# A change to a kernel

A Trainium2 kernel in raw Bass. Each change is traced through the code before it is run; then its result is given, and at the end why.

## The inputs

From the reference program:

~~~python
kernel_name = 'mk_decoder_preln_d1_seqx_r8_d90bc3'
~~~

The reference program's inputs, by name, type and shape:

~~~text
x: float32 [64, 64, 128]
ctx_1024: float32 [64, 64, 128]
L0_attn_W_DQ: float32 [128, 32]
L0_attn_b_DQ: float32 [32]
L0_attn_W_UQ: float32 [32, 1024]
L0_attn_b_UQ: float32 [1024]
L0_attn_W_DKV: float32 [128, 32]
L0_attn_b_DKV: float32 [32]
L0_attn_W_UK: float32 [32, 1024]
L0_attn_b_UK: float32 [1024]
L0_attn_W_UV: float32 [32, 1024]
L0_attn_b_UV: float32 [1024]
L0_attn_W_QR: float32 [32, 256]
L0_attn_b_QR: float32 [256]
L0_attn_W_KR: float32 [128, 32]
L0_attn_b_KR: float32 [32]
L0_attn_W_O: float32 [1024, 128]
L0_attn_b_O: float32 [128]
L0_xattn_Wg: float32 [128, 8]
L0_xattn_bg: float32 [8]
L0_xattn_W1: float32 [8, 128, 512]
L0_xattn_b1: float32 [8, 512]
L0_xattn_W2: float32 [8, 512, 128]
L0_xattn_b2: float32 [8, 128]
L0_ffn_gate_w: float32 [32, 128]
L0_ffn_gate_bias: float32 [32]
L0_ffn_w_gate: float32 [32, 64, 128]
L0_ffn_w_up: float32 [32, 64, 128]
L0_ffn_w_down: float32 [32, 128, 64]
L0_ffn_sh_gate: float32 [128, 128]
L0_ffn_sh_up: float32 [128, 128]
L0_ffn_sh_down: float32 [128, 128]
~~~

## The kernel

This version passes the check below. Parts that the changes do not touch are left out, as marked.

~~~python
import math
from contextlib import ExitStack
import concourse.bass as bass
from concourse import mybir
F32 = mybir.dt.float32
F32R = mybir.dt.float32r
U32 = mybir.dt.uint32
I32 = mybir.dt.int32
ALU = mybir.AluOpType
ACT = mybir.ActivationFunctionType
AX = mybir.AxisListType
ds = bass.ds
P = 128
T, D = 4096, 128
NT = T // P
ST = 512
NS = T // ST
TPS = ST // P
S = 64
SPT = P // S
H, DK, DC, DR = 8, 128, 32, 32
QR = DC + 1
KV = DC + DR
HP = H // 2
KR = S + QR
E1, F1 = 8, 512
FB = F1 // P
NC1 = E1 * FB
NBK = (2 * T + E1 * (ST - 1)) // ST
NCB = NBK * FB
E2, I2 = 32, 64
NP2 = E2 // 2
NC2 = NP2 + 1
GR, GE, TOPG = 8, 4, 4
NG = NC2 // 4 * 3 + 1
NP = 6
RAWS = 8
TURN = {28: (0,), 29: (1,), 30: (2,), 31: (3,), 32: (4,), 33: (5, 6), 34: (7, 8), 35: (9,), 36: (10,), 37: (11, 12)}
# ... lines 39 to 45 stand in the diff
HALVED = NBK - FULLS
HALF_TO = HALF_FROM + 2 * HALVED - 1
def width(b):
    return HALF if HALF_FROM <= b < HALF_TO and (b - HALF_FROM) % 2 == 0 else ST
SCALE2 = 2.5
EPS = 1e-5
HEAD = dict(xn=((-12, 0), (-11, 1), (-9, 2), (-9, 3)), xT=((-7, 0),), xh=((-6, 0),), xl=((-6, 0),), kv=((-5, 0),),
            cq=((-5, 0),), kvS=((-4, 0),), cqS=((-3, 0),), kvlo=((-4, 0),),
# ... lines 54 to 59 stand in the diff
NV = NT - 3
NQ = 4
CTX = dict(turn=(-6, -4, -3, -2), copy=(-4, -3, -2, -1), product=(-3, -2, -1, 0), read=(-2, -1, 0, 1), back=(1, 2))
PARTS = ((0, 4), (4, 8), (8, 16), (16, 32))
def head_steps(n, names):
    return [(name, (n - offset) // TPS, part) for name in names for offset, part in HEAD[name]
            if (n - offset) % TPS == 0 and 0 <= (n - offset) // TPS < NS]
SM_SCALE = 1.0 / math.sqrt(DK + DR)
HUGE = 1e30
LAG1, NB1, WB, XB, BB = 4, 6, 3, 3, 6
LAG2, RB2, CB2, TB2 = 5, 4, 11, 8
FAST, GROWN = 3, (8, 10)
SPLIT, HB2, HALVES = 2, 4, range(5, 17)
BEHIND, EARLY = 8, 5
SC = 4
BG = 2
NBG = NP2 // BG
SLOTS = dict(cmbA=-3, cmbB=-3, paggr=-2, prstd=-2, pnb=0, pxn=1, pxT_ps=3, pxT=3, fxl=4, lg=6, lgS=6, back=7, sc=8, rt_a=9,
             rt_b=10, rt_c=11, rt_d=12, c_ps=19, cT=19, accS=13, tp=14, x2=14)
FIRST = dict(cmbA=4, cmbB=4, paggr=4, pnb=5, pxn=6, pxT_ps=8, pxT=8, fxl=9, lg=10, lgS=10, back=11, sc=11, rt_a=12, rt_b=13,
             rt_c=14, rt_d=15, c_ps=19, cT=19)
def steps_at(i, p):
    steps = [(name, 1) for name, s in FIRST.items() if divmod(s, NC2) == (i, p)]
    return steps + [(name, j) for name, s in SLOTS.items() if name not in ("accS", "tp", "x2")
                    for j in [i + 1 - s // NC2] if s % NC2 == p and 2 <= j < NS]
def weighted_at():
    steps, done = {}, 0
    for n in range(NS * NC2):
        left = NS * NC2 - 1 - n
        last = max(1, done, n + 1 - min(BEHIND, left))
        steps[n], done = range(done, last), last
    assert done == NS * NC2
    return steps
def down_at():
    steps = {n: [] for n in range(NS * NC2 + LAG2)}
    for n, some in weighted_at().items():
        for m in some:
            steps[n + FAST + sum(m >= at for at in GROWN)].append(m)
    assert FAST + len(GROWN) == LAG2
    return steps
def halved_at():
    steps, k = {}, 0
    for n, some in weighted_at().items():
        here = [m for m in some if m % NC2 in HALVES and 1 <= m // NC2 < NS - 1]
        steps[n + SPLIT] = [(m, k + i) for i, m in enumerate(here)]
        k += len(here)
    return steps
class Chain:
    def __init__(self, eng, sem, per=0):
        self.eng, self.sem, self.per, self.base, self.k = eng, sem, per, 0, 0
    def round(self, j):
        self.base, self.k = j * self.per, 0
    def done(self, ins):
        self.k += 1
        ins.then_inc(self.sem, 1)
        self.eng.wait_ge(self.sem, self.base + self.k)
    def end(self):
        assert self.k == self.per, (self.k, self.per)
def decoder_kernel(nc, x, ctx_in, W_DQ, b_DQ, W_UQ, b_UQ, W_DKV, b_DKV, W_UK, b_UK, W_UV, b_UV, W_QR, b_QR,
                   W_KR, b_KR, W_O, b_O, Wg, bg, W1, b1, W2, b2, gate_w, gate_bias, w_gate, w_up, w_down,
                   sh_gate, sh_up, sh_down, out):
    def tiles(ap):
        return ap.rearrange("b s d -> (b s) d").rearrange("(t p) d -> p t d", p=P)
    def row(ap):
        return ap.rearrange("(o n) -> o n", o=1)
    def col(ap):
        return ap.rearrange("(n o) -> n o", o=1)
    x_v, out_v, ctx_v = tiles(x), tiles(out), tiles(ctx_in)
    xs = nc.dram_tensor("x_sorted", ((NBK + SPARE) * ST, D), F32, kind="Internal").ap()
    ys = nc.dram_tensor("y_sorted", ((NBK + SPARE) * ST, D), F32, kind="Internal").ap()
    cs = nc.dram_tensor("c_rows", (NS, E2, ST), F32, kind="Internal").ap()
    xs_v, ys_v = (z.rearrange("(b p t) d -> b p t d", p=P, t=TPS) for z in (xs, ys))
    with ExitStack() as stack:
        def allocator(st):
            return lambda name, shape, dt=F32: st.enter_context(nc.sbuf_tensor(name, shape, dt))
        sb = allocator(stack)
        bank = [stack.enter_context(nc.psum_tensor(f"bank{i}", [P, 512], F32)) for i in range(4)]
        score_banks = stack.enter_context(nc.psum_tensor("score_banks", [P, 2, 512], F32))
        bank += [score_banks[:, i, :] for i in range(2)]
        pair_banks = stack.enter_context(nc.psum_tensor("pair_banks", [P, 2, 512], F32))
# ... lines 140 to 145 left out
        before = sb("before", [P, GR, GR])
# ... lines 147 to 242 left out
        fxh, fxl = (a(n, [P, 2 * ST], F32R) for n in ("fxh", "fxl"))
        cT = a("cT", [P, P])
        lgS = a("lgS", [P, P])
# ... lines 246 to 317 left out
        F = {n: sem("f2_" + n) for n in (
            "up gate act rc t th tl dn accS tp x2 cmb1 cmb bst pstat prstd pnb pxn pxT_ps fxh xT fxl lg lgS back sc cw c_ps cT "
# ... lines 320 to 467 left out
        def _(pool):
# ... lines 469 to 480 left out
            ch.done(pool.memset(wdq_f[:, S + DC:KR], 0.0))
            biases = [(bkv[r * KV:r * KV + DC, :], col(b_DKV)) for r in range(2)]
            biases += [(bkv[r * KV + DC:(r + 1) * KV, :], col(b_KR)) for r in range(2)]
            biases += [(bq[r * S:r * S + DC, :], col(b_DQ)) for r in range(2)]
            for dst, src in biases:
                pool.dma_start(dst, src).then_inc(s_bias, 16)
            def rstd1(part):
                pool.wait_ge(s_stat, part + 1)
                t = slice(*PARTS[part])
                pool.tensor_tensor(mv1[:, t, 1], mv1[:, t, 1], mhalf[:, t], ALU.pow).then_inc(s_pow, 1)
            rstd1(0)
            rstd1(1)
            pool.wait_ge(s_split, 16 * 4)
            split(wdqh[:, :], wdql[:, :], wdq_f[:, :])
            split(wkvh[:, :], wkvl[:, :], wkv_f[:, :]).then_inc(s_gsplit, 1)
            pool.memset(ones_r[:, :], 1.0).then_inc(s_consts, 1)
            rstd1(2)
            pool.memset(meps[:, :], EPS)
            pool.memset(one[:, :], 1.0)
            pool.memset(vf[:, :, :, :, :], 0.0).then_inc(s_zeros, 1)
            pool.memset(wraw[:, WB - 1, 0, :], 0.0).then_inc(s_zeros, 1)
            pool.iota(rev[:, :], pattern=[[-1, E1]], base=E1, channel_multiplier=0,
                      allow_small_or_imprecise_dtypes=True).then_inc(s_consts, 1)
            ch.done(pool.memset(before[:, :, :], 1.0))
            pool.affine_select(out=before[:, :, :], in_=before[:, :, :], compare_op=ALU.is_gt, fill=0.0,
                               base=0, pattern=[[1, GR], [-1, GR]], channel_multiplier=0).then_inc(s_consts, 1)
            pool.iota(thr[:, :], pattern=[[ST, E1]], base=0, channel_multiplier=0,
                      allow_small_or_imprecise_dtypes=True).then_inc(s_consts, 1)
            pool.iota(blk[:, :], pattern=[[1, NBK + 1]], base=0, channel_multiplier=0,
                      allow_small_or_imprecise_dtypes=True)
            pool.iota(mine[:, :], pattern=[[1, 1]], base=0, channel_multiplier=1,
                      allow_small_or_imprecise_dtypes=True).then_inc(s_consts, 1)
            pool.memset(onesM[:, :], 1.0).then_inc(s_consts, 1)
            ch.done(pool.memset(tri[:, :], 1.0))
            pool.affine_select(out=tri[:, :], in_=tri[:, :], compare_op=ALU.is_gt, fill=0.0, base=0,
                               pattern=[[1, P]], channel_multiplier=-1).then_inc(s_consts, 1)
            def normalise_p(n):
                pool.wait_ge(A["rden"], n + 1)
                at = sm[:, n % NP, :].rearrange("p (h t) -> p h t", h=H)
                pool.tensor_tensor(at, at, rden[:, n % NP, :, :].to_broadcast([P, H, S]), ALU.mult)\
                    .then_inc(A["p"], 1)
            def rstd_pair(m):
                pool.wait_ge(A["eps"], m // 2 + 1)
                at = mva[:, (m - 1) % 8:(m - 1) % 8 + 2, 1]
                pool.tensor_tensor(at, at, mhalf[:, 0:2], ALU.pow).then_inc(A["rstd"], 1)
            def scatter(m):
                pool.wait_ge(A["xs"], m + 1)
                if m == 0:
                    pool.wait_ge(s_pos, 1)
                    pool.wait_ge(s_zero, 32)
                for c in range(2):
                    pool.indirect_dma_start(out=xs, out_offset=bass.IndirectOffsetOnAxis(ap=posi[:, m, c:c + 1], axis=0),
                                            in_=xsb[:, m % SC, :], in_offset=None).then_inc(s_sc[m % SC], 16)
            def router1_positions():
                pool.wait_ge(s_cnt, 1)
                pool.wait_ge(s_base, 1)
                ch.done(pool.tensor_tensor(pa[:, :, :], pa[:, :, :], nbase[:, :].unsqueeze(2).to_broadcast([P, E1, NT]),
                                           ALU.add))
                for c, chosen in enumerate((pick, pick2)):
                    ch.done(pool.tensor_tensor(chosen[:, :, :], pa[:, :, :].rearrange("p e t -> p t e"),
                                               chosen[:, :, :], ALU.mult))
                    ch.done(pool.tensor_tensor(fold[:, :, :], chosen[:, :, 0:4], chosen[:, :, 4:8], ALU.add))
                    ch.done(pool.tensor_tensor(fold[:, :, 0:2], fold[:, :, 0:2], fold[:, :, 2:4], ALU.add))
                    ch.done(pool.tensor_tensor(posf[:, :, c:c + 1], fold[:, :, 0:1], fold[:, :, 1:2], ALU.add))
                pool.tensor_copy(posi[:, :, :], posf[:, :, :]).then_inc(s_pos, 1)
            def add_out_bias(m):
                pool.wait_ge(A["xn"], m + 1)
                xr = x_all[:, m * TPS:(m + 1) * TPS, :]
                pool.tensor_tensor(xr, xr, obb[:, :].unsqueeze(1).to_broadcast([P, TPS, D]), ALU.add).then_inc(A["xo"], 1)
            rstd1(3)
            for n in range(NT + TAIL):
                m = n - LAG["norm"]
                if 0 <= m < NV:
                    normalise_p(m)
                if n == 4:
                    pool.wait_ge(s_N, 2)
                if 4 <= n < 4 + PB:
                    add_out_bias(n - 4)
                if n == 7:
                    router1_positions()
# ... lines 561 to 567 stand in the diff
                    scatter(e + 1)
            def w_high(b, part):
                if part == 0:
                    pool.wait_ge(s_w[b % WB], 48 * (b // WB + 1))
                if part == 0:
                    pool.wait_ge(B["up"], FB * (b - 1))
                if part == 1:
                    pool.wait_ge(B["dn"], FB * (b - 1))
                pool.tensor_scalar((W1h, W2h)[part][:, b % 2, :], wraw[:, b % WB, part, :], 1.0, 0.0, ALU.mult,
                                   ALU.add).then_inc(B[("w1h", "w2h")[part]], 1)
            def w2_low(b):
                pool.wait_ge(B["w2h"], b + 1)
                pool.tensor_tensor(W2l[:, b % 2, :], wraw[:, b % WB, 1, :], W2h[:, b % 2, :].bitcast(F32),
                                   ALU.subtract).then_inc(B["w2l"], 1)
            def w1_low(b):
                pool.wait_ge(B["w1h"], b + 1)
                pool.tensor_tensor(W1l[:, b % 2, :], wraw[:, b % WB, 0, :], W1h[:, b % 2, :].bitcast(F32),
                                   ALU.subtract).then_inc(B["w1l"], 1)
            def stored(count):
                pool.wait_ge(s_y[0], 16 * ((count + 1) // 2))
                pool.wait_ge(s_y[1], 16 * (count // 2))
            def gather(j, t):
                if t == 0 and j == 0:
                    stored(HALF_TO)
                if t == 0 and j == 2:
                    stored(NBK)
                if j >= 2 and t == 0:
                    pool.wait_ge(F["cmb"], TPS + 2 * (j - 2))
                for c in range(2):
                    pool.indirect_dma_start(
                        out=yg[:, j % 2, t, c, :], out_offset=None, in_=ys,
                        in_offset=bass.IndirectOffsetOnAxis(ap=posi[:, j * TPS + t, c:c + 1], axis=0))\
                        .then_inc(s_yg0[t] if j == 0 else s_yg[j % 2][t // 2], 16)
            def rstd(j):
                pool.wait_ge(F["pstat"], j + 1)
                pool.tensor_tensor(mvp[:, :, 1], mvp[:, :, 1], meps[:, :], ALU.add).then_inc(F["prstd"], 1)
                pool.wait_ge(F["prstd"], 2 * j + 1)
                pool.tensor_tensor(mvp[:, :, 1], mvp[:, :, 1], mhalf[:, 0:TPS], ALU.pow).then_inc(F["prstd"], 1)
            def combine(j, h):
                pool.wait_ge(s_yg[j % 2][h], 64 * ((j + 1) // 2))
                t = slice(j * TPS + 2 * h, j * TPS + 2 * h + 2)
                for c in range(2):
                    for u in (2 * h, 2 * h + 1):
                        ch.done(pool.tensor_scalar(yg[:, j % 2, u, c, :], yg[:, j % 2, u, c, :],
                                                   wts[:, j * TPS + u, c:c + 1], 0.0, ALU.mult, ALU.add))
                    ins = pool.tensor_tensor(x_all[:, t, :], x_all[:, t, :], yg[:, j % 2, 2 * h:2 * h + 2, c, :], ALU.add)
                    if c == 0:
                        ch.done(ins)
                ins.then_inc(F["cmb"], 1)
            for b in range(2, NBK):
                w_high(b, 0)
                w1_low(b)
                if 0 <= b - FIRST_AT["gather"] < 2:
                    gather(0, b - FIRST_AT["gather"])
                if b == FIRST_AT["gather"] + 2:
                    gather(0, 3)
                w_high(b, 1)
                w2_low(b)
                if b == FIRST_AT["gather"] + 1:
                    gather(0, 2)
                if b == FIRST_AT["rstd"]:
                    rstd(0)
            pool.wait_ge(s_eb, 2)
            first_stores = [pool.value_load(needed[0:1, k:k + 1], min_val=16 * (E1 // 2), max_val=16 * ((NBK + 1 - k) // 2))
                            for k in range(2)]
            for k in range(2):
                pool.wait_ge(s_y[k], first_stores[k])
                pool.tensor_tensor(turn[:, k:k + 1], mhalf[:, 0:1], mhalf[:, 0:1], ALU.mult)
            for t in range(TPS):
                gather(1, t)
            for h in range(2):
                combine(1, h)
            rstd(1)
            for i in range(NS):
                for p in range(NC2):
                    for name, j in steps_at(i, p):
                        if name == "prstd":
                            rstd(j)
                    if i + 2 < NS and p % 2 == 0 and p < 8:
                        gather(i + 2, p // 2)
# ... lines 648 to 650 left out
        def _(act):
# ... lines 652 to 805 left out
            def normalise(j):
                act.wait_ge(F["pnb"], j + 1)
                act.wait_ge(F["pxT_ps"], j)
# ... lines 809 to 812 left out
            def prep_x(j):
                act.wait_ge(F["pxT_ps"], j + 1)
                copy(fxh[:, (j % 2) * ST:(j % 2 + 1) * ST], prep_bank(j)[:, :]).then_inc(F["fxh"], 1)
                if j >= 1:
                    copy(xTt[:, :], bank[7][:, :]).then_inc(F["xT"], 1)
            def prep_lg(j):
                act.wait_ge(F["lg"], j + 1)
                copy(lgS[:, :], prep_bank(j)[:, 0:P]).then_inc(F["lgS"], 1)
            def prep_sc(j):
                act.wait_ge(F["back"], j + 1)
                act.activation(scores[:, :, :], prep_bank(j)[:, P:P + TPS * E2].rearrange("p (t e) -> p t e", t=TPS),
                               ACT.Sigmoid).then_inc(F["sc"], 1)
# ... lines 825 to 829 left out
            for n in range(NCB + LAG1):
# ... lines 831 to 835 left out
                for name, prep in (("pxT", prep_x), ("lgS", prep_lg), ("sc", prep_sc)):
                    if (b, c) == FIRST_AT[name]:
# ... lines 838 to 871 left out
            for i in range(NS):
                for p in range(NC2):
# ... lines 874 to 876 left out
                    for name, j in steps_at(i, p):
                        if name == "pxn":
                            normalise(j)
                        if name == "pxT":
                            prep_x(j)
                        if name == "lgS":
                            prep_lg(j)
                        if name == "sc":
# ... lines 885 to 893 left out
        def _(dve):
# ... lines 895 to 1080 left out
            def needed_ranks():
# ... lines 1082 to 1086 left out
            def needed_pieces():
# ... lines 1088 to 1092 left out
            def needed_slots():
# ... lines 1094 to 1275 left out
            def low_x(j):
                dve.wait_ge(F["fxh"], j + 1)
                dve.wait_ge(F["xT"], j + 1)
                at = slice((j % 2) * ST, (j % 2 + 1) * ST)
                tt(fxl[:, at], prep_bank(j)[:, :], fxh[:, at].bitcast(F32), ALU.subtract).then_inc(F["fxl"], 1)
# ... lines 1281 to 1283 left out
                tt(xr, xr, bank[7][:, :].rearrange("p (t d) -> p t d", t=TPS), ALU.add).then_inc(F["x2"], 1)
            def route_groups(j):
                dve.wait_ge(F["sc"], j + 1)
                pc.done(tt(sb_s[:, :, :], scores[:, :, :], gbias[:, :].unsqueeze(1).to_broadcast([P, TPS, E2]), ALU.add))
                v = sb_s[:, :, :].rearrange("p t (g e) -> p (t g) e", e=GE)
                tt(pairs[:, :, 0:3], v[:, :, 0:3], v[:, :, 1:4], ALU.add)
                tt(pairs[:, :, 3:5], v[:, :, 0:2], v[:, :, 2:4], ALU.add)
                pc.done(tt(pairs[:, :, 5:6], v[:, :, 0:1], v[:, :, 3:4], ALU.add))
                pc.done(dve.tensor_reduce(gsc[:, :, :].rearrange("p t g -> p (t g)"), pairs[:, :, :], AX.X, ALU.max))
            def route_rank(j):
                for t in range(TPS):
                    ins = dve.max(gtop[:, t, :], gsc[:, t, :])
                pc.done(ins)
                pc.done(dve.memset(gtop[:, :, TOPG:8], HUGE))
                apart(dve)
                for t in range(TPS):
                    ins = dve.match_replace(grep[:, t, :], gtop[:, t, :], gsc[:, t, :], -HUGE)
                pc.done(ins)
                pc.done(tt(grep[:, :, :], grep[:, :, :], gsc[:, :, :], ALU.not_equal))
                pc.done(tt(msk[:, :, :].rearrange("p t (g e) -> p (t g) e", e=GE),
                           sb_s[:, :, :].rearrange("p t (g e) -> p (t g) e", e=GE),
                           grep[:, :, :].rearrange("p t g -> p (t g)").unsqueeze(2).to_broadcast([P, TPS * GR, GE]),
                           ALU.mult))
            def route_experts(j):
                apart(dve)
                for t in range(TPS):
                    ins = dve.max(top8[:, t, :], msk[:, t, :])
                pc.done(ins)
                apart(dve)
                for t in range(TPS):
                    ins = dve.match_replace(rep[:, t, :], top8[:, t, :], msk[:, t, :], -HUGE)
                pc.done(ins)
            def route_weights(j):
                pc.done(tt(rep[:, :, :], rep[:, :, :], msk[:, :, :], ALU.not_equal))
                pc.done(tt(rep[:, :, :], rep[:, :, :], scores[:, :, :], ALU.mult))
                pc.done(dve.tensor_reduce(csum[:, :, :], rep[:, :, :], AX.X, ALU.add))
                pc.done(ts(csum[:, :, :], csum[:, :, :], 1e-20, None, ALU.add))
                pc.done(dve.reciprocal(csum[:, :, :], csum[:, :, :]))
                if j >= 1:
                    dve.wait_ge(F["c_ps"], j)
                dve.scalar_tensor_tensor(cw[:, :, :], rep[:, :, :], SCALE2,
                                         csum[:, :, :].to_broadcast([P, TPS, E2]), ALU.mult, ALU.mult)\
                    .then_inc(F["cw"], 1)
            prep = dict(cmbA=lambda j: row_statistics(j, 0), cmbB=lambda j: row_statistics(j, 1), paggr=aggregate, pnb=negated_mean,
                        fxl=low_x, rt_a=route_groups, rt_b=route_rank, rt_c=route_experts, rt_d=route_weights)
            def gated(n):
                dve.wait_ge(F["act"], n + 1)
                dve.wait_ge(F["up"], n + 1)
                if n >= CB2:
                    dve.wait_ge(F["t"], n - CB2 + 1)
                tt(rc_s[:, n % CB2, :], r_s[:, n % RB2, :], bank[3 + n % 3][:, :], ALU.mult).then_inc(F["rc"], 1)
            def weighted(n):
                i, p = n // NC2, n % NC2
                if n >= TB2:
                    dve.wait_ge(F["dn"], n - TB2 + 1)
                dve.wait_ge(F["rc"], n + 1)
                if p == 0:
                    dve.tensor_copy(t_s[:, n % TB2, :], rc_s[:, n % CB2, :]).then_inc(F["t"], 1)
                    return
                if (p - 1) % BG == 0:
                    g = (p - 1) // BG
                    dve.wait_ge(s_bc[g % 4], 32 * (i * NBG // 4 + g // 4 + 1))
                tt(t_s[:, n % TB2, :], rc_s[:, n % CB2, :], bcb[:, p - 1, :], ALU.mult).then_inc(F["t"], 1)
            def combine_first(t):
                dve.wait_ge(s_yg0[t], 32)
                for c in range(2):
                    if c == 1:
                        dve.wait_ge(F["cmb1"], t + 1)
                    xr = x_all[:, t, :]
                    dve.scalar_tensor_tensor(xr, yg[:, 0, t, c, :], wts[:, t, c:c + 1], xr, ALU.mult, ALU.add)\
                        .then_inc(F[("cmb1", "cmb")[c]], 1)
                dve.wait_ge(F["cmb"], t + 1)
                dve.bn_stats(st6p[:, t, :], x_all[:, t, :]).then_inc(F["bst"], 1)
                dve.wait_ge(F["bst"], t + 1)
                ins = dve.bn_aggr(mvp[:, t, :], st6p[:, t, :])
                if t == TPS - 1:
                    ins.then_inc(F["pstat"], 1)
            def normalise_first():
                negated_mean(0)
                for t in range(TPS):
                    ins = ts(xnp[:, t, :], x_all[:, t, :], mvp[:, t, 0:1], mvp[:, t, 1:2], ALU.subtract, ALU.mult)
                ins.then_inc(F["pxn"], 1)
            def features_first():
                dve.wait_ge(F["pxT_ps"], 1)
                dve.tensor_copy(xTt[:, :], prep_bank(0)[:, :]).then_inc(F["xT"], 1)
# ... lines 1369 to 1386 stand in the diff
                    continue
                if c == 2 and b + 1 < NBK:
                    sorted_low(b + 1)
                dve.wait_ge(B["r"], n + 1)
                at = slice(0, width(b))
                tt(h1l[:, n % NB1, at], gate_bank1(n)[:, at], h1h[:, n % NB1, at].bitcast(F32), ALU.subtract)\
                    .then_inc(B["hl"], 1)
                first_supertile(b, c)
            route_rank(0)
            route_experts(0)
            gated(0)
            route_weights(0)
            for n in range(1, 3):
                gated(n)
            def low_t(m, k):
                dve.wait_ge(F["th"], k + 1)
                if k >= HB2:
                    dve.wait_ge(F["dn"], halves[k - HB2] + 1)
                tt(t_l[:, k % HB2, :], t_s[:, m % TB2, :], t_h[:, k % HB2, :].bitcast(F32), ALU.subtract)\
                    .then_inc(F["tl"], 1)
            steps, halved = weighted_at(), halved_at()
            halves = [m for some in halved.values() for m, _ in some]
            for i in range(NS):
                for p in range(NC2):
                    n = i * NC2 + p
                    here = [(name, j) for name, j in steps_at(i, p) if name in prep]
                    for name, j in here:
                        if i == 0 or not name.startswith("rt_"):
                            prep[name](j)
                    if n >= 3:
                        gated(n)
                    if n == 5:
                        dve.wait_ge(s_y[0], 16 * ((NBK + 1) // 2))
                        dve.wait_ge(s_y[1], 16 * (NBK // 2))
                    for m in steps[n]:
                        weighted(m)
                    for name, j in here:
                        if i >= 1 and name.startswith("rt_"):
                            prep[name](j)
                    for m, k in halved.get(n, ()):
                        low_t(m, k)
                    if i >= 1 and p == SLOTS["x2"]:
                        residual(i - 1)
            residual(NS - 1)
        @block.tensor
        def _(pe):
            mm = pe.matmul
            def transpose(dst, src):
                n = src.shape[0]
                return pe.transpose(dst, src, ident[0:n, 0:n])
            def unread(where, count):
                for _ in range(count):
                    mm(where[:, 0:P], ident[:, :], ident[:, :], start=True, stop=True)
            pe.wait_ge(s_ident, 1)
            unread(bank[6], 5)
            pe.wait_ge(s_heads, 16 * 6)
            for n, w in enumerate((wq_a, wk_a, wv_a)):
                for h in range(H):
                    ins = transpose(bank[3 + n][:, h * QR:(h + 1) * QR], w[:, h, :])
                ins.then_inc(s_hps, 1)
            unread(bank[6], 2)
            pe.wait_ge(s_hqk, 2)
            for h in range(H):
                for r in range(2):
                    mm(bank[3][r * S:r * S + DC, h * S:(h + 1) * S], hk[:, h, :], hq[:, h, :], start=True, stop=True)
            pe.wait_ge(s_rope, 16 * 2)
            for h in range(H):
                for r in range(2):
                    mm(bank[3][r * S + DC:(r + 1) * S, h * S:(h + 1) * S], wqr_a[:, h, :], ident[0:QR, 0:S],
                       start=True, stop=True)
            for h in range(H):
                j, k = h // HP, h % HP
                ins = mm(bank[4][j * S:(j + 1) * S, k:k + 1], hq[:, h, :], hkb[:, h, :], start=True, stop=True)
            ins.then_inc(s_gps, 1)
            unread(bank[6], 3)
            def spread_rows():
                pe.wait_ge(s_consts, 3)
                pe.wait_ge(s_small, N_SMALL)
                for at, r in ((64, gbrow), (48, brow)):
                    mm(bank[0][:, at:at + r.shape[1]], ones_r[:, :], r[:, :], start=True, stop=True)
# ... lines 1467 to 1635 left out
            def to_features(b):
# ... lines 1637 to 1641 left out
                if b == FIRST_AT["pxT_ps"][0] + 1:
# ... lines 1643 to 1646 left out
            for n in range(-LEAD, NT + TAIL):
# ... lines 1648 to 1664 left out
                if n in CTX["back"]:
                    logits_back(CTX["back"].index(n))
# ... lines 1667 to 1722 left out
            def up_product(i, p):
                n, w = i * NC2 + p, weights_of(p)
                at = slice((i % 2) * ST, (i % 2 + 1) * ST)
                xh_, xl_ = fxh[:, at], fxl[:, at]
# ... lines 1727 to 1738 left out
            def prep_x(j):
# ... lines 1740 to 1744 left out
                ins.then_inc(F["pxT_ps"], 1)
            def prep_logits(j):
# ... lines 1747 to 1751 left out
                ins.then_inc(F["lg"], 1)
            def prep_back(j):
                pe.wait_ge(F["lgS"], j + 1)
                transpose(prep_bank(j)[:, P:2 * P], lgS[:, :]).then_inc(F["back"], 1)
# ... lines 1756 to 1762 left out
            for n in range(NCB + LAG1):
# ... lines 1764 to 1772 left out
                for name, prep in (("pxT_ps", prep_x), ("lg", prep_logits), ("back", prep_back)):
                    if (b, c) == FIRST_AT[name]:
                        prep(0)
            def down_product(n):
                j, p = n // NC2, n % NC2
                pe.wait_ge(F["t"], n + 1)
                if n == 0:
                    pe.wait_ge(F["sc"], 1)
# ... lines 1781 to 1792 left out
            def to_tokens(j):
# ... lines 1794 to 1796 left out
                if j + 2 < NS:
                    pe.wait_ge(F["sc"], j + 3)
# ... lines 1799 to 1808 left out
            for i in range(NS):
                for p in range(NC2):
# ... lines 1811 to 1813 left out
                    for name, j in steps_at(i, p):
                        if name == "pxT_ps":
                            prep_x(j)
                        if name == "lg":
                            prep_logits(j)
                        if name == "back":
# ... lines 1820 to 1849 left out
~~~

## The check

Each version is built for the chip and then run in the instruction-level simulator with its race detector on. The run must end, and the outputs must be finite and agree with the reference within bounds. A version can fail by a data race, a semaphore race, a deadlock, NaN or inf, wrong values, a read of memory that it has not written, or a refusal by the build. The simulator fills memory that was never written with NaN and refuses most reads of bytes that still belong to an earlier tile.

## Change 1, to the kernel above

~~~diff
--- before.py
+++ after.py
@@ -39,7 +39,7 @@
 FB2 = (2, 3, 1, 2, 3, 1, 4, 5, 2, 4, 1, 2, 3)
 FIRST_W = {20: (0, 0), 21: (0, 1), 22: (1, 0), 23: (1, 1)}
 FIRST_AT = dict(gather=17, cmb=((18, 1), (18, 3), (19, 1), (19, 3)), rstd=20, pxn=(20, 1), pxT_ps=(21, 0), pxT=(21, 0),
-                lg=(22, 0), lgS=(22, 1), back=(22, 2), sc=(22, 3), rt_a=(23, 0))
+                lg=(22, 0), lgS=(22, 1), back=(22, 2), sc=(23, 0), rt_a=(23, 0))
 HALF = ST // 2
 FULLS, HALF_FROM = 16, 2
 SPARE = FULLS // 2
@@ -54,6 +54,7 @@
             keys=((-3, 0), (-3, 1), (-2, 2), (-2, 3)), kst=((-2, 0), (-2, 1), (-1, 2), (-1, 3)), v=((0, 0),), vh=((1, 0),))
 LAG = dict(exp=1, sum=2, norm=3, pT=4, u=5, out=6, rstd=7, xs=8, scatter=9)
 LATE = NT - 8
+SINGLE = LATE - 2
 LEAD = 12
 TAIL = 10
 PB = 4
@@ -561,7 +562,9 @@
                 o, e = n - LAG["rstd"], n - LAG["scatter"]
                 if 0 <= o < LATE and o % 2 == 1:
                     rstd_pair(o)
-                if 0 <= e < NT and e % 2 == 0:
+                if 0 <= e < SINGLE:
+                    scatter(e)
+                if SINGLE <= e < NT and e % 2 == 0:
                     scatter(e)
                     if LATE <= e + 3 < NT:
                         rstd_pair(e + 3)
@@ -1369,18 +1372,18 @@
             def first_supertile(b, c):
                 if (b, c) in FIRST_AT["cmb"]:
                     combine_first(FIRST_AT["cmb"].index((b, c)))
-                for at, piece in (((15, 1), needed_ranks), ((16, 1), needed_pieces), ((17, 1), needed_slots)):
+                for at, piece in (((9, 1), needed_ranks), ((11, 1), needed_pieces), ((13, 1), needed_slots)):
                     if (b, c) == at:
                         piece()
                 if (b, c) == FIRST_AT["pxn"]:
                     normalise_first()
-                if (b, c) == FIRST_AT["pxT"]:
-                    features_first()
-                    low_x(0)
             for n in range(NCB + LAG1 + 1):
                 b, c = n // FB, n % FB
                 if c == 0 and 0 <= b - 2 < NBK:
                     y_out(b - 2)
+                if (b, c) == FIRST_AT["pxT"]:
+                    features_first()
+                    low_x(0)
                 if (b, c) == FIRST_AT["rt_a"]:
                     route_groups(0)
                 if n >= NCB:
~~~

### Trace

1. The hunks, in order.
 - `FIRST_AT["sc"]` goes from (22, 3) to (23, 0). This touches `scores`, `prep_bank(0)` and F["sc"].
 - `SINGLE = LATE - 2` is new: NT = 32, LATE = 24, so SINGLE = 22.
 - Pool's scatter loop issues one tile per trip for e < 22, and pairs from 22. It touches `xsb`, `posi`, `xs` and `s_sc`.
 - `needed_ranks`, `needed_pieces` and `needed_slots` go from blocks 15, 16, 17 to 9, 11, 13.
 - `features_first()` and `low_x(0)` go from the end of DVE trip (21, 0) to its start, after `y_out`. They touch `xTt`, `fxl`, `fxh` and `prep_bank(0)`.

2. Constants. NBK = (8192 + 8*511)//512 = 12280//512 = 23, FB = 4, NCB = 92. (23, 0) is therefore n = 92. ACT runs `range(NCB + LAG1)`, 0..95, so the trip exists. Lines 831 to 835, ahead of the `FIRST_AT` match, are left out; the printed lines show no skip there.

3. Can `sc` at n = 92 make a cycle? `prep_sc(0)` waits for `F["back"]` 1, which PE gives in trip (22, 2), n = 90. DVE reaches `route_groups(0)` at n = 92 and waits `F["sc"], 1`. That DVE trip has issued `y_out(21)` before it, and h1l up to n = 91. ACT's `prep_sc` names only PE's product. PE's trip 90 precedes all of this, so the chain is PE 90, ACT 92, DVE 92, with no edge back in the printed code.

4. Could PE overwrite `prep_bank(0)` before the later Sigmoid reads it? The second stage has `if n == 0: pe.wait_ge(F["sc"], 1)` in `down_product`, an explicit wait on the read itself. `steps_at` places `prep_x(1)` at i = 0, p = 8; `down_at` issues down 0 a few steps into that stage. Which bank `prep_bank` names, and what PE writes at the end of stage one, is left out. The printed wait names the new position just as well.

5. Scatter coverage. With e = n - 9: e = 0 (n = 9), 1, 2, ..., 21 (n = 30) go singly. At e = 22 come scatter(22), `rstd_pair(25)`, scatter(23); e = 24 gives 24, `rstd_pair(27)`, 25; e = 30 gives 30, 31, and 33 < 32 is false. Every tile 0..31 appears once, in order. The old inner `rstd_pair(e + 3)` needs e >= 21, so the first even one is 22; no call is lost by taking e < 22 out. The other call covers odd o < 24, so pairs 1..23 and 25..31 remain.

6. Does a later scatter(odd e) starve anyone? Scatter(1) moves from n = 9 to n = 10, behind `normalise_p(7)` and `rstd_pair(3)`. `xsb` has SC = 4 slots, so slot 1 is next wanted by tile 5, whose xs stage (lag 8, issued with tile 4) is trip 12. The `rstd_pair(3)` wait is for eps of tiles 2 and 3, well before that. In the middle, scatter(11) at n = 20 follows `rstd_pair(13)`, and its slot is next used by tile 15 at trip 22. No wait of Pool in the moved gap depends on the slot that the scatter frees.

7. Does the data wait stay? `scatter` itself keeps `pool.wait_ge(A["xs"], m + 1)`, and the m == 0 waits for `s_pos` and `s_zero`. Each `s_sc[m % SC]` still gets 32 per tile in the same tile order, so readers of those counts see the same values.

8. Needed pieces. Their bodies are left out. Order ranks, pieces, slots is kept on one engine; Pool reads `needed` only after the block loop behind `pool.wait_ge(s_eb, 2)`. Their router inputs are made in the attention stage, before blocks 9 to 13. No printed writer of their inputs lies between block 9 and block 17.

9. `features_first` early: does PE need DVE's later work of trip 84 to send pxT_ps? `prep_x(0)` runs in PE trip 84 and its input `xnp` was finished in DVE trip (20, 1). Down products there lag by LAG1 = 4, thus h1l(80), already issued; `y_out(19)` also precedes. h1l(84) and `sorted_low(22)` (trip 86) serve later PE work. The cycle is not there in what is printed.

10. Do the moved reads keep their order? `features_first` waits `pxT_ps` 1; `low_x` waits `fxh` 1 and `xT` 1 before reading `prep_bank(0)` and `fxh`. ACT's fxh copy waits only pxT_ps, as does the xTt copy: two reads of one bank, with the same waits in either position. The Trainium skill's PSUM page says that even two engines' reads of one bank can collide on silicon, but this edit creates no new pair and no unordered write.

11. Weighing: the riskiest new access is the Sigmoid's read of `prep_bank(0)` at n = 92, closed by `pe.wait_ge(F["sc"], 1)`; the riskiest order is DVE's early wait on PE in trip 84, closed by the four-trip lag. The remaining doubt sits in omitted lines. The forecast is a pass.

Verdict before the run: it passes the check (chance of passing: 82 in 100).

### Result

The version failed with a data race.

~~~text
PsumBankConflict: PSUM bank conflict (core 0): Activation READ(pair_banks) and the earlier DVE READ(pair_banks) both use PSUM bank 6, partitions 0-31, and nothing orders them: the earlier instruction is DVE instruction #641 and engine Activation is only synchronized with DVE instructions through #637.
Prior Instruction I-6108 : DVE TensorCopy wait:S[f2_pxT_ps]>=1 out=[dt.float32@xTt_set:[[512, 128], [1, 512]]] in=[dt.float32@pair_banks_set:[[1024, 128], [1, 512]]]  update:S[f2_xT]++1
Current Instruction I-3994 : ACT Activation wait:S[f2_pxT_ps]>=1 out=[dt.float32r@fxh_set:[[1024, 128], [1, 512]]] in=[dt.float32@pair_banks_set:[[1024, 128], [1, 512]], 0, 1, 0] func=ActivationFunctionType.Copy  update:S[f2_fxh]++1
~~~

## Trying a fix

The message sets the Activation read of bank 6, the copy of `pair_banks` into `fxh`, against the earlier DVE read, instruction #641, the TensorCopy into `xTt`. Activation is synchronized with DVE only through #637. Both reads wait only for f2_pxT_ps >= 1, so PE releases them together. Before the change, `features_first()` stood behind `dve.wait_ge(B["r"], n + 1)` with n = 84; likely that count comes from ACT after `prep_x(0)`, which ordered the DVE read last. The hunk that lifts `features_first()` to the start of the trip takes it ahead of that wait. The wait for `fxh` in `low_x` comes one instruction too late. The repair has to order the two reads. Waiting for F["fxh"] inside `features_first` keeps the new position. For j >= 1 ACT makes both copies itself, so no other printed place has the slip.

~~~diff
--- before.py
+++ after.py
@@ -1369,4 +1369,5 @@
             def features_first():
                 dve.wait_ge(F["pxT_ps"], 1)
+                dve.wait_ge(F["fxh"], 1)
                 dve.tensor_copy(xTt[:, :], prep_bank(0)[:, :]).then_inc(F["xT"], 1)
             def first_supertile(b, c):
~~~

ACT raises F["fxh"] on completing its read, so the DVE copy follows it. `low_x(0)` already waits for the same count directly afterwards, and `prep_x(0)` on ACT does not wait for F["xT"], so the added wait should close no cycle. No count changes. What remains is a second fault hidden behind the first, chiefly around the Sigmoid at n = 92 or in the left-out bodies of the moved `needed_` functions. A pass is the likelier end. Chance of passing: 86 in 100.

The patched version passed the check.

The pass confirms that ordering the two reads ends the fault, though the patched version was not run on a chip. It cures it and gives up only the overlap of the two reads, which was the fault. The wait for `pxT_ps` in front is now redundant but harmless. That the count of B["r"] comes from ACT after `prep_x(0)` was a guess at left-out lines. No run tested the other hunks alone.

## Why change 1 failed

The rule, in the message and on the Trainium skill's PSUM page, is that two engines on one bank and quadrant need an order, reads included. One PE increment that releases both readers gives none.

In the passing kernel the order came from the place in DVE's trip (21, 0), likely through its wait for B["r"].

A chip would be harmed where the reads overlap: the page reports a ScalarE read with a VectorE read raising `PSUM_COLLISION`, with mostly wrong reader data.

The trace in hindsight. Step 10 went wrong. It saw "two reads of one bank, with the same waits in either position", cited the page that says such reads can collide, and dismissed the pair because the edit "creates no new pair". It compared only the waits inside the two functions. An order that came only from the place in DVE's trip goes with the place. `dve.wait_ge(F["pxT_ps"], 1)` and `act.wait_ge(F["pxT_ps"], j + 1)` at j = 0 give the two reads no order in either position. The question left was which wait ahead of the old place, and not ahead of the new one, had ordered them.

Step 11 then looked for risk elsewhere, and step 9 asked only about a cycle on the moved call.

Step 5's coverage holds on a recount: tiles 0 to 21 singly, then pairs to 31.

To carry over. When a PSUM read moves within an engine's stream, check that some wait still orders it against every other engine's access to that bank and quadrant, reads included: either the read waits for the other access to complete, or the other access waits for the read. Two readers released by the same semaphore count are unordered unless another wait orders them.
